# A change to a kernel

A Trainium2 kernel in Tile for eight cores. Each change is traced through the code before it is run; then its result is given, and at the end why.

## The inputs

From the reference program:

~~~python
kernel_name = 'mk_adaln_ffn_d1_seqx_r8_eb8bde'
~~~

The reference program's inputs, by name, type and shape, before any split over the cores:

~~~text
x: bfloat16 [128, 32, 256]
cond_2048: bfloat16 [128, 256]
L0_cond_W_ih: bfloat16 [256, 768]
L0_cond_W_hh: bfloat16 [256, 768]
L0_cond_b_ih: bfloat16 [768]
L0_cond_b_hh: bfloat16 [768]
L0_ffn_w_gate_up: bfloat16 [2048, 256]
L0_ffn_w_proj: bfloat16 [256, 1024]
~~~

## The kernel

This version passes the check below. Lines that stand in the diff are not repeated here, as marked.

~~~python
import concourse.bass as bass
import concourse.tile as tile
from concourse import mybir
F32 = mybir.dt.float32
BF = mybir.dt.bfloat16
ACTF = mybir.ActivationFunctionType
# ... lines 7 to 12 stand in the diff
        "x": (CORES, None, None),
        "cond_2048": (CORES, None),
        "L0_ffn_w_gate_up": (CORES, None),
        "L0_ffn_w_proj": (None, CORES),
    }
def kernel(tc, ins, outs):
    nc = tc.nc
    x, cond = ins["x"], ins["cond_2048"]
    w_ih, w_hh = ins["L0_cond_W_ih"], ins["L0_cond_W_hh"]
    b_ih, b_hh = ins["L0_cond_b_ih"], ins["L0_cond_b_hh"]
    w_gu, w_pj = ins["L0_ffn_w_gate_up"], ins["L0_ffn_w_proj"]
    out = outs[0]
# ... lines 25 to 68 stand in the diff
        )
        nc.sync.dma_start(
            out=wn[:, 8:12, :].rearrange("p (a g) e -> p a (g e)", a=2),
            in_=w_pj[:, :].rearrange("(a p) h -> p a h", p=128),
        )
        for c in range(1, 4):
            nc.sync.dma_start(out=xt[c][:], in_=xsrc(8 * c, 8))
        for i, (t0, n) in enumerate(groups):
            if n == 8:
                xtail[i] = xt[t0 // 8]
            else:
                xtail[i] = cp.tile([n * B, 256], BF, name=f"xtail{i}")
                nc.sync.dma_start(out=xtail[i][:], in_=xsrc(t0, n))
        nc.gpsimd.memset(ident[:], 0.0)
        nc.gpsimd.affine_select(
            out=ident[:], in_=ident[:], compare_op=ALU.not_equal, fill=1.0,
            base=0, pattern=[[-1, 128]], channel_multiplier=1,
# ... lines 86 to 95 stand in the diff
            base=-6, pattern=[[-1, 6]], channel_multiplier=1,
        )
        nc.gpsimd.affine_select(
# ... lines 99 to 119 stand in the diff
                replica_groups=group,
                shared_outs=[every[:]] + [r[:] for r in recv],
                sems=1 + len(groups),
# ... lines 123 to 200 stand in the diff
            live = [0]
# ... lines 202 to 327 stand in the diff
            def quant_transpose():
                p = pp.tile([128, 768], BF, name="g")
                w = wq[:].rearrange("p g e -> p (g e)")
                for k in range(2):
                    for a in range(2):
                        nc.tensor.transpose(p[:, k * 256 + a * 128 : k * 256 + a * 128 + 128],
# ... lines 334 to 426 stand in the diff
~~~

## The check

Each version is built for the chip and then run in the instruction-level simulator with its race detector on. The run must end, and the outputs must be finite and agree with the reference within bounds. A version can fail by a data race, a semaphore race, a deadlock, NaN or inf, wrong values, a read of memory that it has not written, or a refusal by the build. The simulator fills memory that was never written with NaN and refuses most reads of bytes that still belong to an earlier tile. Tile gives a tile its slot at its first write; tiles of one tag take their slots in the order in which the code first writes them, while other ready work may be reordered; a deadlock over slots is found when the kernel is built.

## Change 1, to the kernel above

~~~diff
--- before.py
+++ after.py
@@ -7,6 +7,7 @@
 ALU = mybir.AluOpType
 ET = mybir.EngineType
 B, T, D, H = 16, 32, 256, 1024
+EPS = 1.1920928955078125e-07
 CORES = ("core_a", "core_b", "hbm")
 def input_shard_spec():
     return {
@@ -25,44 +26,57 @@
     group = [list(range(8))]
     with (
         tc.sbuf_pool(name="const", bufs=1) as cp,
-        tc.sbuf_pool(name="work", bufs=3) as wp,
-        tc.psum_pool(name="psum", bufs=2) as pp,
+        tc.sbuf_pool(name="work", bufs=4) as wp,
+        tc.psum_pool(name="ring", bufs=1) as rp,
+        tc.psum_pool(name="psum", bufs=6) as pp,
     ):
         ident = cp.tile([128, 128], BF, name="ident")
         xt = [cp.tile([128, 256], BF, name=f"xt{c}") for c in range(4)]
-        xtail = {}
-        wih = cp.tile([128, 2, 768], BF, name="wih")
-        whh = cp.tile([128, 2, 768], BF, name="whh")
+        wih_rn = cp.tile([128, 2, 2, 256], BF, name="wih_rn")
+        wih_z = cp.tile([128, 2, 256], BF, name="wih_z")
+        whh_rn = cp.tile([128, 2, 2, 256], BF, name="whh_rn")
+        whh_z = cp.tile([128, 2, 256], BF, name="whh_z")
+        whv = cp.tile([128, 2, 2, 256], BF, name="whv")
         ct = cp.tile([B, 256], BF, name="ct")
         bias = cp.tile([12, 128], BF, name="bias")
         wn = cp.tile([128, 12, 64], BF, name="wn")
-        x2 = [cp.tile([128, 2, 128], BF, name=f"x2_{c}") for c in range(4)]
-        x4 = [cp.tile([128, 2, 128], BF, name=f"x4_{c}") for c in range(4)]
+        x2 = cp.tile([128, 2, T * B], BF, name="x2")
+        x4 = cp.tile([128, 2, T * B], BF, name="x4")
         hT = cp.tile([128, 2, T * B], BF, name="hT")
         h0 = cp.tile([128, 2, B], BF, name="h0")
         H0 = cp.tile([128, 2, B], BF, name="H0")
         wsend = cp.tile([128, 768], BF, name="wsend")
         every = cp.tile([128, 8, 768], BF, name="every")
-        tr = [cp.tile([128, 2, B, 2], F32, name=f"tr{i}") for i in range(2)]
         selz = cp.tile([12, 6], BF, name="selz")
         sel4 = cp.tile([12, 6], BF, name="sel4")
-        selR = cp.tile([12, 2, B], BF, name="selR")
-        selZ = cp.tile([12, 2, B], BF, name="selZ")
+        selRZ = cp.tile([12, 2, 2, B], BF, name="selRZ")
         selN = cp.tile([12, 2, B, 2], BF, name="selN")
+        tRZ = cp.tile([128, 2, 2, B], F32, name="tRZ")
+        tN = cp.tile([128, 2, B, 2], F32, name="tN")
+        tr = [cp.tile([128, 2, B, 2], F32, name=f"tr{i}") for i in range(2)]
         ones = cp.tile([128, 1], BF, name="ones")
         mhalf = cp.tile([128, 1], F32, name="mhalf")
         warm = cp.tile([128, 8], F32, name="warm")
         pieces = [(4 * i, 4, 4) for i in range(7)] + [(28, 2, 8), (30, 1, 8), (31, 1, 4)]
         groups = [(0, 8), (8, 8), (16, 8), (24, 6), (30, 2)]
         recv = [cp.tile([128, n, 256], BF, name=f"recv{i}") for i, (_, n) in enumerate(groups)]
+        xtail = {}
+        RZ = rp.tile([128, 8, 2, 2, B], F32, name="RZ")
+        Nb = rp.tile([128, 8, 2, B, 2], F32, name="Nb")
         def xsrc(t0, n):
             return x[:, t0 : t0 + n, :].rearrange("b t d -> t b d")
-        nc.sync.dma_start(out=xt[0][:], in_=xsrc(0, 8))
-        nc.scalar.dma_start(out=bias[0:6, :], in_=b_ih[:].rearrange("(m p) -> m p", p=128))
-        nc.scalar.dma_start(out=bias[6:12, :], in_=b_hh[:].rearrange("(m p) -> m p", p=128))
-        nc.sync.dma_start(out=wih[:], in_=w_ih[:, :].rearrange("(k p) n -> p k n", p=128))
-        nc.scalar.dma_start(out=ct[:], in_=cond[:, :])
-        nc.sync.dma_start(out=whh[:], in_=w_hh[:, :].rearrange("(k p) n -> p k n", p=128))
+        def wsrc(w, g):
+            return w[:, g * 256 : g * 256 + 256].rearrange("(k p) n -> p k n", p=128)
+        nc.gpsimd.dma_start(out=bias[0:6, :], in_=b_ih[:].rearrange("(m p) -> m p", p=128))
+        nc.gpsimd.dma_start(out=bias[6:12, :], in_=b_hh[:].rearrange("(m p) -> m p", p=128))
+        nc.gpsimd.dma_start(out=ct[:], in_=cond[:, :])
+        nc.sync.dma_start(out=wih_rn[:, :, 0, :], in_=wsrc(w_ih, 0))
+        nc.scalar.dma_start(out=xt[0][:], in_=xsrc(0, 8))
+        nc.sync.dma_start(out=wih_rn[:, :, 1, :], in_=wsrc(w_ih, 2))
+        nc.scalar.dma_start(out=whh_rn[:, :, 0, :], in_=wsrc(w_hh, 0))
+        nc.sync.dma_start(out=whh_rn[:, :, 1, :], in_=wsrc(w_hh, 2))
+        nc.scalar.dma_start(out=wih_z[:], in_=wsrc(w_ih, 1))
+        nc.sync.dma_start(out=whh_z[:], in_=wsrc(w_hh, 1))
         nc.sync.dma_start(
             out=wn[:, 0:8, :].rearrange("p (a g) e -> p a (g e)", a=2),
             in_=w_gu[:, :].rearrange("(a p) d -> p a d", p=128),
@@ -86,10 +100,10 @@
         )
         nc.vector.memset(warm[:], 0.0)
         nc.scalar.activation(out=warm[:], in_=warm[:], func=ACTF.Silu)
+        nc.vector.memset(ones[:], 1.0 / H)
+        nc.vector.memset(mhalf[:], -0.5)
         for i in range(2):
             nc.vector.memset(tr[i][:], 0.0)
-        nc.vector.memset(ones[:], 1.0)
-        nc.vector.memset(mhalf[:], -0.5)
         nc.gpsimd.memset(selz[:], 0.0)
         nc.gpsimd.affine_select(
             out=selz[:], in_=selz[:], compare_op=ALU.not_equal, fill=2.0,
@@ -99,21 +113,18 @@
             out=sel4[:], in_=selz[:], compare_op=ALU.not_equal, fill=4.0,
             base=0, pattern=[[-1, 6]], channel_multiplier=1,
         )
-        nc.gpsimd.tensor_copy(
+        nc.vector.tensor_copy(
             out=selN[:, :, :, 0], in_=selz[:, 4:6].unsqueeze(2).to_broadcast([12, 2, B])
         )
-        nc.gpsimd.tensor_copy(
+        nc.vector.tensor_copy(
             out=selN[:, :, :, 1], in_=sel4[:, 4:6].unsqueeze(2).to_broadcast([12, 2, B])
         )
         nc.gpsimd.affine_select(
-            out=selz[:], in_=selz[:], compare_op=ALU.not_equal, fill=2.0,
+            out=sel4[:], in_=selz[:], compare_op=ALU.not_equal, fill=2.0,
             base=0, pattern=[[-1, 6]], channel_multiplier=1,
         )
-        nc.gpsimd.tensor_copy(
-            out=selR[:], in_=selz[:, 0:2].unsqueeze(2).to_broadcast([12, 2, B])
-        )
-        nc.gpsimd.tensor_copy(
-            out=selZ[:], in_=selz[:, 2:4].unsqueeze(2).to_broadcast([12, 2, B])
+        nc.vector.tensor_copy(
+            out=selRZ[:].rearrange("p g m b -> p (g m) b"), in_=sel4[:, 0:4].unsqueeze(2).to_broadcast([12, 4, B])
         )
         with (
             tc.collective(
@@ -123,78 +134,50 @@
             ) as cc,
             tc.manual_schedule(engines={ET.PE, ET.Activation, ET.DVE, ET.Pool}),
         ):
-            mm = nc.tensor.matmul
+            def mm(o, lhsT, rhs, start=False):
+                nc.tensor.matmul(o, lhsT=lhsT, rhs=rhs, start=start, stop=False, skip_group_check=True)
+            pe_q, gi_q, act_q, dve_q, pool_q = [], [], [], [], []
             def x_transpose(c):
                 p = pp.tile([128, 2, 128], BF, name="g")
                 for k in range(2):
                     nc.tensor.transpose(p[:, k, :], xt[c][:, k * 128 : (k + 1) * 128], ident[:])
                 return p
-            def x_copy(c, p):
-                if c:
-                    nc.scalar.mul(out=x2[c][:], in_=p[:], mul=2.0)
-                else:
-                    nc.vector.tensor_scalar_mul(x2[c][:], p[:], 2.0)
-                nc.vector.tensor_scalar_mul(x4[c][:], p[:], 4.0)
-            Rt, Zt, Nt = {}, {}, {}
-            def gi_items(c):
+            def gi(g, t0, n):
+                ts = slice(t0 * B, (t0 + n) * B)
                 items = []
-                def openR():
-                    Rt[c // 2] = pp.tile([128, 16, 2, B], F32, name="r")
-                    mm(Rt[c // 2][:], lhsT=bias[:], rhs=selR[:].unsqueeze(1).to_broadcast([12, 16, 2, B]),
-                       start=True, stop=False, skip_group_check=True)
-                def openZ():
-                    Zt[c // 2] = pp.tile([128, 16, 2, B], F32, name="z")
-                    mm(Zt[c // 2][:], lhsT=bias[:], rhs=selZ[:].unsqueeze(1).to_broadcast([12, 16, 2, B]),
-                       start=True, stop=False, skip_group_check=True)
-                def openN():
-                    Nt[c] = pp.tile([128, 8, 2, B, 2], F32, name="n")
-                    mm(Nt[c][:].rearrange("p t m b s -> p t (m b s)"), lhsT=bias[:],
-                       rhs=selN[:].rearrange("p m b s -> p (m b s)").unsqueeze(1).to_broadcast([12, 8, 64]),
-                       start=True, stop=False, skip_group_check=True)
-                ts = slice(8 * (c % 2), 8 * (c % 2) + 8)
-                def one(g, m, k):
-                    lhsT = wih[:, k, g * 256 + m * 128 : g * 256 + m * 128 + 128]
-                    if g == 2:
-                        mm(Nt[c][:, :, m, :, 1], lhsT=lhsT, rhs=x4[c][:, k, :].rearrange("p (t b) -> p t b", b=B),
-                           start=False, stop=False, skip_group_check=True)
-                    else:
-                        dst = (Rt if g == 0 else Zt)[c // 2]
-                        mm(dst[:, ts, m, :], lhsT=lhsT, rhs=x2[c][:, k, :].rearrange("p (t b) -> p t b", b=B),
-                           start=False, stop=False, skip_group_check=True)
-                if c % 2 == 0:
-                    items.append((512, openR))
                 for m in range(2):
                     for k in range(2):
-                        items.append((128, lambda m=m, k=k: one(0, m, k)))
-                items.append((512, openN))
+                        def one(m=m, k=k):
+                            src = (x4 if g == 2 else x2)[:, k, ts].rearrange("p (t b) -> p t b", b=B)
+                            if g == 0:
+                                mm(RZ[:, t0 % 8 : t0 % 8 + n, 0, m, :], wih_rn[:, k, 0, m * 128 : m * 128 + 128], src)
+                            elif g == 2:
+                                mm(Nb[:, t0 % 8 : t0 % 8 + n, m, :, 1], wih_rn[:, k, 1, m * 128 : m * 128 + 128], src)
+                            else:
+                                mm(RZ[:, t0 % 8 : t0 % 8 + n, 1, m, :], wih_z[:, k, m * 128 : m * 128 + 128], src)
+                        items.append((max(32, n * B), one))
+                return items
+            def refill(g, t0):
+                if g == 2:
+                    o = Nb[:, t0 % 8 : t0 % 8 + 4].rearrange("p t m b s -> p t (m b s)")
+                    i = tN[:].rearrange("p m b s -> p (m b s)")
+                else:
+                    o = RZ[:, t0 % 8 : t0 % 8 + 4].rearrange("p t g m b -> p t (g m b)")
+                    i = tRZ[:].rearrange("p g m b -> p (g m b)")
+                nc.scalar.copy(o, i.unsqueeze(1).to_broadcast([128, 4, 64]))
+            def hr(t, w, v):
                 for m in range(2):
                     for k in range(2):
-                        items.append((128, lambda m=m, k=k: one(2, m, k)))
-                if c % 2 == 0:
-                    items.append((512, openZ))
+                        mm(RZ[:, t % 8, 0, m, :], w[:, k, 0, m * 128 : m * 128 + 128], v[:, k, :])
+            def hn(t, w, v):
                 for m in range(2):
                     for k in range(2):
-                        items.append((128, lambda m=m, k=k: one(1, m, k)))
-                return items
-            def wblk(g, m, k):
-                return whh[:, k, g * 256 + m * 128 : g * 256 + m * 128 + 128]
-            def hr(t, v):
-                for m in range(2):
-                    for k in range(2):
-                        mm(Rt[t // 16][:, t % 16, m, :], lhsT=wblk(0, m, k), rhs=v[:, k, :],
-                           start=False, stop=False, skip_group_check=True)
+                        mm(Nb[:, t % 8, m, :, :], w[:, k, 1, m * 128 : m * 128 + 128],
+                           v[:, k, :].unsqueeze(2).to_broadcast([128, B, 2]))
             def hz(t, v):
                 for m in range(2):
                     for k in range(2):
-                        mm(Zt[t // 16][:, t % 16, m, :], lhsT=wblk(1, m, k), rhs=v[:, k, :],
-                           start=False, stop=False, skip_group_check=True)
-            def hn(t, v):
-                for m in range(2):
-                    for k in range(2):
-                        mm(Nt[t // 8][:, t % 8, m, :, :], lhsT=wblk(2, m, k),
-                           rhs=v[:, k, :].unsqueeze(2).to_broadcast([128, B, 2]),
-                           start=False, stop=False, skip_group_check=True)
-            pe_q, gi_q, act_q, dve_q, pool_q = [], [], [], [], []
+                        mm(RZ[:, t % 8, 1, m, :], whh_z[:, k, m * 128 : m * 128 + 128], v[:, k, :])
             hm = [cp.tile([128, 8, n * B], BF, name=f"hm{i}") for i, (_, n) in enumerate(groups)]
             sq = [cp.tile([128, 8, n * B], BF, name=f"sq{i}") for i, (_, n) in enumerate(groups)]
             todo = [8 * n for _, n in groups]
@@ -202,126 +185,120 @@
             def unit(i, j0):
                 t0, n, nj = pieces[i]
                 nt = n * B
-                last = t0 == T - 1
                 gr = [q for q, (g0, gn) in enumerate(groups) if g0 <= t0 < g0 + gn][0]
                 off = (t0 - groups[gr][0]) * B
-                g = pp.tile([128, 2, nj, nt], F32, name="g")
-                first = True
-                for a in range(nj):
+                st = {}
+                def pe(a):
+                    if a == 0:
+                        st["g"] = pp.tile([128, 2, nj, nt], F32, name="g")
                     j = j0 + a
                     for s in range(2):
                         for k in range(2):
                             o = k * 256 + (j % 2) * 128
-                            rhs = Hlast[0][:, k, :] if last else hT[:, k, t0 * B : t0 * B + nt]
-                            mm(g[:, s, a, :], lhsT=every[:, 4 * s + j // 2, o : o + 128], rhs=rhs,
-                               start=first, stop=False, skip_group_check=True)
-                            first = False
+                            mm(st["g"][:, s, a, :], every[:, 4 * s + j // 2, o : o + 128], hT[:, k, t0 * B : t0 * B + nt],
+                               start=a == 0 and s == 0 and k == 0)
+                    if a == nj - 1:
+                        act_q.append((60 + nj * nt * 0.84, b))
                 def b():
                     sl = wp.tile([128, nj, nt], BF, name="sl")
-                    nc.scalar.activation(out=sl[:], in_=g[:, 0], func=ACTF.Silu, scale=0.5 if last else 1.0)
+                    nc.scalar.activation(out=sl[:], in_=st["g"][:, 0], func=ACTF.Silu, scale=0.5)
+                    hj = hm[gr][:, j0 : j0 + nj, off : off + nt]
                     def c():
-                        hj = hm[gr][:, j0 : j0 + nj, off : off + nt]
-                        if last:
-                            nc.vector.scalar_tensor_tensor(out=hj, in0=g[:, 1], scalar=0.5, in1=sl[:], op0=ALU.mult, op1=ALU.mult)
-                        else:
-                            nc.vector.tensor_mul(hj, sl[:], g[:, 1])
+                        nc.vector.tensor_mul(hj, sl[:], st["g"][:, 1])
                         live[0] -= 1
-                        def d():
-                            nc.gpsimd.tensor_mul(sq[gr][:, j0 : j0 + nj, off : off + nt], hj, hj)
-                            todo[gr] -= nj * n
-                            if gr == len(groups) - 1:
-                                if last:
-                                    pe_q.extend([(280, lambda j=j: proj(gr, j, 1), j == 0) for j in range(j0, j0 + nj)])
-                            elif todo[gr] == 0:
-                                pe_q[0:0] = [(280, lambda j=j: proj(gr, j, 1), j == 0) for j in range(8)]
-                        pool_q.append(d)
-                    dve_q.append((70 + nj * nt, c))
-                act_q.append(b)
+                    def d():
+                        nc.vector.tensor_mul(sq[gr][:, j0 : j0 + nj, off : off + nt], hj, hj)
+                        todo[gr] -= nj * n
+                        if todo[gr] == 0:
+                            pe_q[0:0] = [(288, lambda j=j: proj(gr, j), j == 0) for j in range(8)]
+                    dve_q.append((70 + nj * nt * 1.04, c))
+                    dve_q.append((70 + nj * nt * 0.52, d))
+                return [(4 * max(32, nt), lambda a=a: pe(a), a == 0) for a in range(nj)]
             po = {}
-            def proj(i, j0, nj):
+            def proj(i, j):
                 t0, n = groups[i]
                 nt = n * B
-                if j0 == 0:
+                if j == 0:
                     po[i] = pp.tile([128, 257], F32, name="g")
+                    for jj in range(8):
+                        mm(po[i][:nt, 256:257], sq[i][:, jj, :], ones[:], start=jj == 0)
                 p = po[i]
-                for j in range(j0, j0 + nj):
-                    mm(p[:nt, 0:256], lhsT=hm[i][:, j, :], rhs=every[:, j, 512:768],
-                       start=j == 0, stop=False, skip_group_check=True)
-                    mm(p[:nt, 256:257], lhsT=sq[i][:, j, :], rhs=ones[:], start=False, stop=False, skip_group_check=True)
-                if j0 + nj == 8:
+                mm(p[:nt, 0:256], hm[i][:, j, :], every[:, j, 512:768])
+                if j == 0:
+                    ms = wp.tile([128, 1], F32, name="ms")
+                    inv = wp.tile([128, 1], F32, name="inv")
+                    ot = wp.tile([128, 256], BF, name="ot")
+                    st = {"f": f"{i}"}
                     def e():
-                        ms = wp.tile([128, 1], F32, name="ms")
-                        nc.vector.tensor_scalar(out=ms[:nt], in0=p[:nt, 256:257], scalar1=1.0 / H,
-                                                scalar2=1.1920928955078125e-07, op0=ALU.mult, op1=ALU.add)
-                        inv = wp.tile([128, 1], F32, name="inv")
-                        def pw():
-                            nc.gpsimd.tensor_tensor(out=inv[:nt], in0=ms[:nt], in1=mhalf[:nt], op=ALU.pow)
-                            ot = wp.tile([128, 256], BF, name="ot")
-                            def f(h):
-                                cs = slice(128 * h, 128 * h + 128)
-                                nc.vector.scalar_tensor_tensor(out=ot[:nt, cs], in0=p[:nt, cs], scalar=inv[:nt],
-                                                               in1=xtail[i][:nt, cs], op0=ALU.mult, op1=ALU.add)
-                                if h:
-                                    live[0] -= 1
-                                    pool_q.append(lambda: send(i, ot))
-                            dve_q.append((260, lambda: f(0)))
-                            dve_q.append((260, lambda: f(1)))
-                        pool_q.append(pw)
+                        nc.vector.tensor_scalar_add(ms[:nt], p[:nt, 256:257], 4 * EPS)
+                        pool_q.append(lambda: nc.gpsimd.tensor_tensor(
+                            out=inv[:nt], in0=ms[:nt], in1=mhalf[:nt], op=ALU.pow))
+                    po[i, "v"] = (inv, ot)
                     dve_q.insert(0, (75, e))
+                if j == 7:
+                    inv, ot = po[i, "v"]
+                    def f(h):
+                        cs = slice(128 * h, 128 * h + 128)
+                        nc.vector.scalar_tensor_tensor(out=ot[:nt, cs], in0=p[:nt, cs], scalar=inv[:nt],
+                                                       in1=xtail[i][:nt, cs], op0=ALU.mult, op1=ALU.add)
+                        if h:
+                            live[0] -= 1
+                            pool_q.append(lambda: send(i, ot))
+                    dve_q.append((260, lambda: f(0)))
+                    dve_q.append((260, lambda: f(1)))
             def send(i, ot):
                 t0, n = groups[i]
                 nt = n * B
-                cc.remote_dma_broadcast_einops(recv[i][:], ot[:nt], remote_sem=cc.sems[1 + i], repeat="R (t b) f -> S (R b) t f", sizes={"t": n, "b": B})
+                cc.remote_dma_broadcast_einops(recv[i][:], ot[:nt], remote_sem=cc.sems[1 + i],
+                                               repeat="R (t b) f -> S (R b) t f", sizes={"t": n, "b": B})
                 cc.wait_inc(cc.sems[1 + i], 16, acquire=[recv[i][:]])
-                nc.sync.dma_start(
-                    out=out[:, t0 : t0 + n, :], in_=recv[i][:],
-                )
+                nc.sync.dma_start(out=out[:, t0 : t0 + n, :], in_=recv[i][:])
             def run_pe(budget):
                 while pe_q and budget > 0:
                     cost, f, need = pe_q[0]
-                    if need and live[0] >= 2:
+                    if need and live[0] >= 5:
                         break
                     pe_q.pop(0)
                     live[0] += need
                     f()
                     budget -= cost
-            def flush(q):
-                for _ in range(len(q)):
-                    q.pop(0)()
-            def flush_dve(budget):
-                while dve_q and budget > 0:
-                    cost, f = dve_q[0]
-                    if cost > budget:
-                        break
-                    dve_q.pop(0)
-                    f()
-                    budget -= cost
+            def flush(q, budget=None):
+                while q:
+                    if budget is not None:
+                        if q[0][0] > budget:
+                            break
+                        budget -= q[0][0]
+                        q.pop(0)[1]()
+                    else:
+                        q.pop(0)()
             asum = cp.tile([128, 12], F32, name="asum")
             sc = cp.tile([128, 12], BF, name="scl")
-            hf = cp.tile([128, 12], F32, name="hf")
+            hf = cp.tile([128, 2, 12], F32, name="hf")
             m1 = cp.tile([128, 12, 64], BF, name="m1")
             m2 = cp.tile([128, 12, 64], BF, name="m2")
             wq = cp.tile([128, 12, 64], BF, name="wq")
             qdone = []
             def quant_items():
+                qs = [slice(4 * i, 4 * i + 4) for i in range(3)]
+                def bc(v, q):
+                    return v[:, q].unsqueeze(2).to_broadcast([128, 4, 64])
                 def red(q):
                     nc.vector.tensor_reduce(out=asum[:, q], in_=wn[:, q], axis=mybir.AxisListType.X, op=ALU.add,
                                             apply_absolute_value=True)
                 def scales():
                     nc.vector.tensor_scalar(out=sc[:], in0=asum[:], scalar1=1.0 / 64, scalar2=1e-8, op0=ALU.mult, op1=ALU.max)
-                    nc.vector.tensor_scalar_mul(hf[:], sc[:], 0.5)
+                    nc.vector.tensor_scalar_mul(hf[:, 0], sc[:], 0.5)
+                    nc.vector.tensor_scalar_mul(hf[:, 1], sc[:], -0.5)
                 def cmp1(q):
-                    nc.vector.tensor_tensor(out=m1[:, q], in0=wn[:, q], in1=hf[:, q].unsqueeze(2).to_broadcast([128, 4, 64]), op=ALU.is_gt)
+                    nc.vector.tensor_tensor(out=m1[:, q], in0=wn[:, q], in1=bc(hf[:, 0], q), op=ALU.is_gt)
                 def cmp2(q):
-                    nc.vector.scalar_tensor_tensor(out=m2[:, q], in0=wn[:, q], scalar=-1.0,
-                                                   in1=hf[:, q].unsqueeze(2).to_broadcast([128, 4, 64]), op0=ALU.mult, op1=ALU.is_gt)
+                    nc.vector.tensor_tensor(out=m2[:, q], in0=wn[:, q], in1=bc(hf[:, 1], q), op=ALU.is_lt)
                     def pl():
                         nc.gpsimd.tensor_tensor(out=m1[:, q], in0=m1[:, q], in1=m2[:, q], op=ALU.subtract)
-                        nc.gpsimd.tensor_tensor(out=wq[:, q], in0=m1[:, q], in1=sc[:, q].unsqueeze(2).to_broadcast([128, 4, 64]), op=ALU.mult)
+                        nc.gpsimd.tensor_tensor(out=wq[:, q], in0=m1[:, q], in1=bc(sc, q), op=ALU.mult)
                         qdone.append(q)
                     pool_q.append(pl)
-                qs = [slice(4 * i, 4 * i + 4) for i in range(3)]
-                its = [(330, lambda q=q: red(q)) for q in qs] + [(160, scales)]
+                its = [(330, lambda q=q: red(q)) for q in qs] + [(200, scales)]
                 for q in qs:
                     its += [(330, lambda q=q: cmp1(q)), (330, lambda q=q: cmp2(q))]
                 return its
@@ -334,93 +311,110 @@
                                             w[:, a * 256 + k * 128 : a * 256 + k * 128 + 128], ident[:])
                 for a in range(2):
                     nc.tensor.transpose(p[:, 512 + a * 128 : 640 + a * 128], w[:, 512 + a * 128 : 640 + a * 128], ident[:])
-                def cp1():
-                    nc.scalar.copy(wsend[:, 0:384], p[:, 0:384])
-                    nc.scalar.copy(wsend[:, 384:768], p[:, 384:768])
-                act_q.append(cp1)
+                act_q.insert(0, (380, lambda: nc.scalar.copy(wsend[:, 384:768], p[:, 384:768])))
+                act_q.insert(0, (380, lambda: nc.scalar.copy(wsend[:, 0:384], p[:, 0:384])))
             def wgather():
                 cc.remote_dma_broadcast_einops(every[:], wsend[:], remote_sem=cc.sems[0], repeat="R p f -> S p R f")
                 cc.wait_inc(cc.sems[0], 16, acquire=[every[:]])
+            mm(RZ[:].rearrange("p t g m b -> p t (g m b)"), bias[:],
+               selRZ[:].rearrange("p g m b -> p (g m b)").unsqueeze(1).to_broadcast([12, 8, 64]), start=True)
+            mm(Nb[:].rearrange("p t m b s -> p t (m b s)"), bias[:],
+               selN[:].rearrange("p m b s -> p (m b s)").unsqueeze(1).to_broadcast([12, 8, 64]), start=True)
             p0 = x_transpose(0)
-            x_copy(0, p0)
+            nc.vector.tensor_scalar_mul(x2[:, :, 0:32], p0[:, :, 0:32], 2.0)
+            nc.vector.tensor_scalar_mul(x4[:, :, 0:32], p0[:, :, 0:32], 4.0)
             pc = pp.tile([128, 2, B], BF, name="g")
             for k in range(2):
                 nc.tensor.transpose(pc[:, k, :], ct[:, k * 128 : (k + 1) * 128], ident[:B, :B])
             nc.vector.tensor_scalar_mul(H0[:], pc[:], 2.0)
             nc.vector.tensor_copy(h0[:], pc[:])
-            first = gi_items(0)
-            for cost, f in sorted(first, key=lambda cf: -cf[0]):
+            nc.vector.tensor_scalar_mul(x2[:, :, 32:128], p0[:, :, 32:128], 2.0)
+            nc.vector.tensor_scalar_mul(x4[:, :, 32:128], p0[:, :, 32:128], 4.0)
+            for _, f in gi(0, 0, 2) + gi(2, 0, 2):
                 f()
+            nc.gpsimd.tensor_scalar_mul(whv[:], whh_rn[:], 0.5)
             dve_q.extend(quant_items())
-            Hlast = [None]
             wt, queued = None, set()
             h_prev = h0[:]
             u = v = None
+            ob = lambda t: Nb[:, t % 8].rearrange("p m b s -> p (m b s)")
             for t in range(T):
+                Rt, Nt, Zt = RZ[:, t % 8, 0], Nb[:, t % 8], RZ[:, t % 8, 1]
+                trt = tr[t % 2]
                 if t == 0:
-                    hr(0, H0)
-                    hn(0, H0)
+                    hr(0, whh_rn, H0)
+                    hn(0, whh_rn, H0)
+                    for _, f in gi(1, 0, 2):
+                        f()
                     hz(0, H0)
                 else:
-                    hr(t, u)
-                    hn(t, u)
+                    hr(t, whh_rn, u)
+                    hn(t, whh_rn, u)
                     hz(t, Hs)
-                nc.scalar.activation(out=tr[t % 2][:, :, :, 1], in_=Rt[t // 16][:, t % 16], func=ACTF.Tanh, scale=0.25)
+                nc.scalar.activation(out=trt[:, :, :, 1], in_=Rt, func=ACTF.Tanh, scale=0.25)
                 if t:
-                    flush_dve(470)
-                    flush(pool_q)
-                s = wp.tile([128, 64], F32, name="s")
+                    flush(dve_q, 480)
                 nc.vector.tensor_tensor_scan(
-                    out=s[:], data0=tr[t % 2][:].rearrange("p m b s -> p (m b s)"),
-                    data1=Nt[t // 8][:, t % 8].rearrange("p m b s -> p (m b s)"),
-                    initial=0.0, op0=ALU.mult, op1=ALU.add)
+                    out=Nt.rearrange("p m b s -> p (m b s)"), data0=trt[:].rearrange("p m b s -> p (m b s)"),
+                    data1=Nt.rearrange("p m b s -> p (m b s)"), initial=0.0, op0=ALU.mult, op1=ALU.add)
                 tz = wp.tile([128, 2, B], F32, name="tz")
-                nc.scalar.activation(out=tz[:], in_=Zt[t // 16][:, t % 16], func=ACTF.Tanh, scale=0.25)
+                nc.scalar.activation(out=tz[:], in_=Zt, func=ACTF.Tanh, scale=0.25)
                 v = wp.tile([128, 2, B], BF, name="v")
                 nc.vector.scalar_tensor_tensor(out=v[:], in0=tz[:], scalar=1.0, in1=h_prev, op0=ALU.add, op1=ALU.mult)
-                n_ = wp.tile([128, 2, B], F32, name="n_")
-                nc.scalar.activation(
-                    out=n_[:], in_=s[:].rearrange("p (m b s) -> p m b s", m=2, s=2)[:, :, :, 1], func=ACTF.Tanh, scale=0.25)
+                if t:
+                    flush(dve_q, 210)
+                nc.scalar.activation(out=Nt[:, :, :, 1], in_=Nt[:, :, :, 1], func=ACTF.Tanh, scale=0.25)
                 u = wp.tile([128, 2, B], BF, name="u")
-                nc.vector.scalar_tensor_tensor(out=u[:], in0=tz[:], scalar=1.0, in1=n_[:], op0=ALU.subtract, op1=ALU.mult,
-                                               reverse0=True)
+                nc.vector.scalar_tensor_tensor(out=u[:], in0=tz[:], scalar=1.0, in1=Nt[:, :, :, 1], op0=ALU.subtract,
+                                               op1=ALU.mult, reverse0=True)
+                Hs = hT[:, :, t * B : (t + 1) * B]
+                nc.vector.scalar_tensor_tensor(out=Hs, in0=v[:], scalar=1.0 if t == 0 else 0.5, in1=u[:],
+                                               op0=ALU.mult, op1=ALU.add)
+                if t == 0:
+                    for _, f in gi(0, 2, 6) + gi(2, 2, 6) + gi(1, 2, 6):
+                        f()
+                    pt = pp.tile([128, 128], F32, name="g")
+                    mm(pt[:, 0:64], bias[:], selN[:].rearrange("p m b s -> p (m b s)"), start=True)
+                    mm(pt[:, 64:128], bias[:], selRZ[:].rearrange("p g m b -> p (g m b)"))
+                    act_q.append((160, lambda: nc.scalar.copy(tN[:].rearrange("p m b s -> p (m b s)"), pt[:, 0:64])))
+                    act_q.append((160, lambda: nc.scalar.copy(tRZ[:].rearrange("p g m b -> p (g m b)"), pt[:, 64:128])))
                 if 1 <= t <= 3:
-                    x_copy(t, x_transpose(t))
-                if t % 8 == 2 and t + 8 < T:
-                    gi_q.extend(gi_items(t // 8 + 1))
+                    p = x_transpose(t)
+                    cs = slice(t * 128, t * 128 + 128)
+                    act_q.append((300, lambda cs=cs, p=p: nc.scalar.mul(out=x2[:, :, cs], in_=p[:], mul=2.0)))
+                    act_q.append((300, lambda cs=cs, p=p: nc.scalar.mul(out=x4[:, :, cs], in_=p[:], mul=4.0)))
+                if t % 4 == 3 and 8 <= t + 5 < T:
+                    n0 = t + 5
+                    act_q.insert(0, (310, lambda n0=n0: (refill(2, n0), gi_q.extend(gi(2, n0, 4)))))
+                    act_q.insert(0, (310, lambda n0=n0: (refill(0, n0), gi_q.extend(gi(0, n0, 4) + gi(1, n0, 4)))))
                 if len(qdone) == 3 and wt is None:
                     wt = t
                     quant_transpose()
+                if wt is not None and t == wt + 1:
                     pool_q.append(wgather)
                 for i, (t0, n, nj) in enumerate(pieces):
-                    if i not in queued and t >= t0 + n and wt is not None and t >= wt + 3:
+                    if i not in queued and t >= t0 + n and wt is not None and t >= wt + 5:
                         queued.add(i)
                         for j0 in range(0, 8, nj):
-                            pe_q.append((4 * nj * max(32, n * B), lambda i=i, j0=j0: unit(i, j0), True))
-                quota = -(-len(gi_q) // max(1, 7 - t % 8))
+                            pe_q.extend(unit(i, j0))
                 spent = 0
-                for _ in range(quota):
+                while gi_q and spent < 300:
                     cost, f = gi_q.pop(0)
                     f()
                     spent += cost
-                run_pe(1200 - spent)
-                flush(act_q)
+                run_pe((1000 if wt is None or t < wt + 8 else 1300) - spent)
+                flush(act_q, 620)
+                flush(pool_q)
                 if t + 1 < T:
-                    hr(t + 1, v)
-                    hn(t + 1, v)
-                Hs = wp.tile([128, 2, B], BF, name="Hs")
-                nc.vector.tensor_add(Hs[:], u[:], v[:])
-                if t + 1 < T:
-                    hdst = hT[:, :, t * B : (t + 1) * B]
-                    nc.gpsimd.tensor_scalar_mul(hdst, Hs[:], 0.5)
-                    h_prev = hdst
-            Hlast[0] = Hs
-            i = len(pieces) - 1
-            assert len(queued) == i
-            for j0 in range(0, 8, pieces[i][2]):
-                pe_q.append((0, lambda i=i, j0=j0: unit(i, j0), True))
+                    hr(t + 1, whh_rn if t == 0 else whv, v)
+                    hn(t + 1, whh_rn if t == 0 else whv, v)
+                h_prev = Hs
+            for i, (t0, n, nj) in enumerate(pieces):
+                if i not in queued:
+                    for j0 in range(0, 8, nj):
+                        pe_q.extend(unit(i, j0))
             while pe_q or act_q or dve_q or pool_q:
-                run_pe(600)
-                flush(act_q)
-                flush_dve(99999)
+                run_pe(1100)
+                flush(act_q, 1e9)
+                flush(dve_q, 1e9)
                 flush(pool_q)
~~~

### Trace

1. The hunks in the diff's order.
   - Constants: adds `EPS`.
   - Pools: "work" becomes 4 deep, a new PSUM pool "ring" holds `RZ` and `Nb`, and "psum" goes to 6 bufs.
   - Weights are split into `wih_rn`, `wih_z`, `whh_rn`, `whh_z`, `whv`, with the first loads, `bias` and `ct` among them, on three queues. `x2` and `x4` become single tiles, and `hT` now holds the doubled state.
   - Selectors: `selRZ` replaces `selR` and `selZ`, built from `sel4`. `ones` becomes 1/H.
   - Gates: a ring of 8 steps, refilled by `refill`.
   - Feed-forward: `unit` is split per column block; `proj` computes the mean square first.
   - Queues: `flush(q, budget)` replaces the unbounded `flush(act_q)`, and act entries carry costs. `quant_transpose` inserts two copies at the front of `act_q`, and `wgather` is queued at `wt + 1`.
   - Loop: reordered, with new budgets and thresholds.

2. PSUM space. `RZ` is 8·2·2·16 fp32 = 2048 bytes, one bank, and `Nb` is 8·2·16·2 fp32 = 2048 bytes, one bank. Tag "g" has at most 2·4·64·4 = 2048 bytes for `nj=4`, and 2·8·32·4 = 2048 for `(28, 2, 8)`. The sum is 2 + 6 = 8 banks, exactly the total.

3. Does a refilled ring slot still accumulate? The openings with `start=True` write all 512 columns of each bank, so every bit is set. The Trainium skill's PSUM page says that ScalarE and VectorE writes neither set nor clear the bits, and that a matmul without the first flag adds where the bit is set. `refill` writes the bias and later matmuls add to it. No other group opens in these two banks, so the ring accumulates as meant.

4. Does a refill overwrite a live slot? At t=3, `n0 = 8` covers slots 0 to 3, whose last readers, `u` and the `tz` activation of step 3, are already issued. At t=7 it covers slots 4 to 7, likewise finished. The template comes from `pt`, copied through `act_q` at t=0 at cost 160+160, within 620. That is before the first refill.

5. Are the refilled gates complete in time? At t=3 the two refills cost 310+310 = 620, and both run. They queue 12 items of cost 64. `while gi_q and spent < 300` takes 5 per step: t=4 five, t=5 five, t=6 two. Step 8 finds them complete. Chunk 1 of `x2` and `x4` was copied at t=1 (600 of 620), so its reads follow its writes.

6. Operands of the new vector work. The scan has `data0` in SBUF and `data1` in `Nb`, written back in place to fp32 PSUM. `u` reads `tz` from SBUF and `Nt` from PSUM. Each has one PSUM tensor input, which the PSUM page allows. `whv` on GpSimd reads and writes SBUF only.

7. Scale of the state. `Hs = v·0.5 + u` with `v = (tz+1)·h_prev` carries 2h. At t=0, `v` uses `h0` undoubled with factor 1.0, which agrees. `whv` is half of `whh_rn` for the later `v`. Silu has scale 0.5, the up branch stays doubled, and so the mean square is four times larger: `4 * EPS` matches, and the doubling cancels in `p·inv`.

8. When does quantization finish? `dve_q` starts with three `red` at 330, `scales` at 200, then six comparisons at 330. Each step t≥1 flushes with budgets 480 and 210.
   - t=1: one `red`; 150 is left and 330 stops it. The 210 flush takes nothing.
   - t=2: the second `red`.
   - t=3: the third `red`; `scales` does not fit in 150 but fits in 210.
   - t=4 to t=9: one comparison per step, in the order cmp1, cmp2 for each `q`. The last cmp2 runs at t=9.

   Its `pl` goes to `pool_q` and runs at the end of t=9, after that step's test of `len(qdone) == 3`. The test succeeds at t=10, so `wt = 10`.

9. What does `act_q` hold at t=10? The chunk 3 copies waited at t=3 behind the refills and ran at t=4 (300+300). The refills of t=7 ran at t=7. No feed-forward unit is queued before `wt + 5`. The queue is therefore empty until `quant_transpose` inserts `wsend[:, 384:768]` at the front and then `wsend[:, 0:384]` ahead of it, each costing 380. `flush(act_q, 620)` takes `wsend[:, 0:384]`, leaving 240. The next entry gives 380 > 240 and `break`. After t=10 only columns 0 to 383 are written.

10. What happens at t=11? `t % 4 == 3` and `n0 = 16`, so 8 <= 16 < 32 holds. Two refills go in by `act_q.insert(0, ...)`, ahead of the waiting copy. Then `t == wt + 1` holds, and `pool_q.append(wgather)` runs. `flush(act_q, 620)` takes 310 and then 310, leaving 0; the copy of `wsend[:, 384:768]` gives 380 > 0 and stays. The next line, `flush(pool_q)`, has no budget and calls `wgather`, which issues `cc.remote_dma_broadcast_einops(every[:], wsend[:], ...)`.

11. Does any other line write `wsend[:, 384:768]` before that? The only writers printed are the two copies in `quant_transpose`. The second is emitted at t=12, when the queue holds it alone and 380 fits in 620. Tile derives dependencies from the order in which accesses are traced, so the broadcast at t=11 has no writer of the upper half to wait on. The late copy can only be ordered after the read. `wsend` lives in the bufs=1 const pool under its own name, so these bytes have never been written and hold NaN.

12. Is the upper half used? `unit` with k=1 and odd j reads `every[..., 384:512]`, and `proj` reads `every[:, j, 512:768]`. NaN would pass into every gate sum that uses them and into the outputs. The symptom downstream is NaN; the first event is the broadcast's read of unwritten bytes.

13. Remaining places, briefly. `live[0] >= 5` leaves one of the six "g" slots free. The `proj` squares are emitted in `d` before `todo[gr]` reaches 0, so `sq` is complete before `proj`. The refill of t=11 runs at t=11, so its gates are in time too.

14. Forecast. The queue arithmetic is fixed when the kernel is traced, so the fault arises on every schedule: 380+380 exceeds 620 at t=10, and the refills of t=11 take the whole budget ahead of the second copy. The broadcast then reads half of `wsend` unwritten. That read comes before the NaN it would spread, so a read of never-written memory is expected as the first failure, with NaN as the nearest alternative label.

Verdict before the run: it reads memory that it has not written, or goes out of bounds (chance of passing: 5 in 100).

### Result

The version read memory that it had not written, or went out of bounds.

~~~text
concourse.bass_interp.WorkerFailure: Worker process crashed during simulation: 5 (exit code 1), 6 (exit code 1)
Worker 5 raised RuntimeError: Attempt to read data for sbuf tensor wsend_124 (id: 24) accessed memory that's partially uninitialized
(The other workers' errors are in this exception's `raised`, and on stderr.)
~~~

## Trying a fix

Steps 9 to 11 found this fault: the tensor `wsend_124` (id: 24) in worker 5's message is `wsend`, and its uninitialized part is columns 384 to 767. The repair tried here ties `wgather` to that second copy, because a step number by itself does not show that the copy has been issued once `act_q` has a budget.

~~~diff
--- before.py
+++ after.py
@@ -312,5 +312,5 @@
                 for a in range(2):
                     nc.tensor.transpose(p[:, 512 + a * 128 : 640 + a * 128], w[:, 512 + a * 128 : 640 + a * 128], ident[:])
-                act_q.insert(0, (380, lambda: nc.scalar.copy(wsend[:, 384:768], p[:, 384:768])))
+                act_q.insert(0, (380, lambda: (nc.scalar.copy(wsend[:, 384:768], p[:, 384:768]), pool_q.append(wgather))))
                 act_q.insert(0, (380, lambda: nc.scalar.copy(wsend[:, 0:384], p[:, 0:384])))
             def wgather():
@@ -391,6 +391,4 @@
                     wt = t
                     quant_transpose()
-                if wt is not None and t == wt + 1:
-                    pool_q.append(wgather)
                 for i, (t0, n, nj) in enumerate(pieces):
                     if i not in queued and t >= t0 + n and wt is not None and t >= wt + 5:
~~~

The lower copy stays ahead of the upper one, and only the upper one queues `wgather`, so both halves are traced before the broadcast. By the queue arithmetic this moves it to t=12, still ahead of the first `unit` at t=15. No tile is added, and the transposed "g" tile is released before any unit needs a slot. The remaining risk is a second fault in the ring or in the final drain, hidden so far; a count of the queues shows none. Chance of passing: 82 in 100.

The patched version passed the check.

The run confirms that both halves of `wsend` are written before the broadcast reads them, and the rest of the change passes in the simulator; the patched version was not run on a chip. It cures the fault: the send follows its last source copy. By the queue count it moves from t=11 to t=12. Another place for a repair, not tried here, was the front insert of the refills, which displaces the waiting copy.

## Why change 1 failed

The rule comes from the check: a version may not read memory that it has not written. Tile orders a read behind the writes traced before it, so the send has to be traced after both copies.

Before the change `cp1` made both copies in one entry. `wgather` was queued in the same step, and the unbudgeted `flush(act_q)` came before the next `flush(pool_q)`. A chip would be harmed by the failing version: the send would push whatever the unwritten half held into weights that `unit` and `proj` use.

The trace in hindsight. The forecast before the first run was right, by the right cause. Steps 8 to 11 decided it, and recounted, `wt = 10` holds.

Step 5 holds in "t=4 five, t=5 five, t=6 two": the `gi` items are queued inside the flush at t=3, after that step's `gi_q` loop, so t=4 is their first trip. Four items each from `gi(2)`, `gi(0)` and `gi(1)` make the 12.

The message confirms the tile but not the half or the step. The patched version's pass bears out the ring, scan and `proj` steps in the simulator only.

To carry over. When a reader that was queued with its writers is moved to a fixed step while the writers go into a cost-limited queue, sum the costs against the budget, including later front inserts, to see whether every write is issued before the read.
